# A change to a kernel

A Trainium2 kernel in raw Bass. Each change is traced through the code before it is run; then its result is given, and at the end why.

## The inputs

The reference program's inputs, by name, type and shape:

~~~text
x: float32 [32, 112, 256]
ctx_768: float32 [32, 375, 192]
L0_xattn_Wq: float32 [256, 1024]
L0_xattn_Wkv: float32 [192, 2048]
L0_xattn_Wproj: float32 [1024, 256]
L0_xattn_bproj: float32 [256]
L0_ffn_gate_w: float32 [256, 8]
L0_ffn_gate_up_w: float32 [8, 256, 1024]
L0_ffn_down_w: float32 [8, 512, 256]
~~~

## The kernel

This version passes the check below. Parts that the changes do not touch are left out, as marked.

~~~python
from contextlib import ExitStack
import numpy as np
import concourse.bass as bass
from concourse import mybir
from concourse.alu_op_type import AluOpType as ALU
F32 = mybir.dt.float32
F32R = mybir.dt.float32r
BF16 = mybir.dt.bfloat16
I32 = mybir.dt.int32
U32 = mybir.dt.uint32
ACT = mybir.ActivationFunctionType
AX = mybir.AxisListType
B, LQ, C = 32, 112, 256
LKV, CTX = 375, 192
H, DK = 16, 64
HD = H * DK
P = 128
NP = B // 2
KT, KR = 3, LKV // 3
LKE = LKV + 1
NJ = HD // P
HB = H // 2
HP = H // 2
HALF = HP // 2
NS = 4
CT = CTX - P
EPS = 1e-5
SCALE = DK ** -0.5
E, FF = 8, 512
TOK = B * LQ
CAP = TOK // P * P
assert CAP == TOK
STRIDE = CAP + P
NT = (2 * TOK + E * (P - 1)) // P
assert NT % 4 == 3
IDLE = NT - 2 * TOK // P
FJ = FF // P
W = C + 2
def ahead(odd, s):
    first = [("K", 2 * s), ("V", ((0, 2), (1, 0), (1, 2))[s]) if s < 3 else ("K", 7)]
    if odd:
        second = [("K", 2 * s + 1), ("q", s)] if s < 3 else [("q", s)]
    else:
        second = [("K", 2 * s + 1), ("q", HALF + s)] if s < 3 else [("xT", 0)]
    third = {0: [], 1: [("V", (1, 1))], 2: [("V", (0, 0))], 3: [("V", (0, 1))]}[s]
    if not odd:
        third = {2: [("q", 7)], 3: [("xT", 1)]}.get(s, []) + third
    return [(odd, s, part, kind, a) for part, items in enumerate((first, second, third)) for kind, a in items]
PAIR = [it for odd in (0, 1) for s in range(NS) for it in ahead(odd, s)]
assert len(PAIR) % 2 == 0 and [it[3] for it in PAIR[-2:]] == ["q", "V"]
START = [(1, -1, 0, kind, a) for kind, a in (
    ("xT", 0), ("xT", 1), ("K", 0), ("K", 1), ("K", 2), ("K", 3), ("q", 0), ("q", 1), ("V", (0, 0)),
    ("K", 4), ("K", 5), ("q", 2), ("K", 6), ("K", 7), ("q", 3), ("V", (0, 1)))]
assert len(START) % 2 == 0
LAST = [it for it in PAIR if it[3] != "xT" and not (it[0] and (it[3] in "Kq" or it[4] in ((0, 0), (0, 1))))]
def n_split(items):
    return sum(it[3] != "V" for it in items)
class Ahead:
    def __init__(self, i):
        self.items = START if i is None else LAST if isinstance(i, int) and i == NP - 1 else PAIR
        k = 0 if i is None else i
        base = 0 if i is None else 1
        self.first = i is None
# ... lines 64 to 66 left out
        self.bank0 = base * len(START) % 2
    def at(self, odd, step):
        return [[k for k, it in enumerate(self.items) if it[:3] == (odd, step, part)] for part in range(3)]
    def find(self, odd, kind, a):
        return [k for k, it in enumerate(self.items) if (it[0], it[3], it[4]) == (odd, kind, a)][0]
    def bank(self, k):
        return (self.bank0 + k) % 2
    def made(self, k):
        return self.n0 + k + 1
    def split(self, k):
        return self.split0 + n_split(self.items[:k + 1])
    def values(self, k):
        return self.v0 + k + 1 - n_split(self.items[:k + 1])
    def split_in_pair_before(self, odd, kind, a):
        k = [n for n, it in enumerate(PAIR) if (it[0], it[3], it[4]) == (odd, kind, a)][0]
        return self.split0 - n_split(PAIR[k + 1:])
def known(v):
    return isinstance(v, int)
def there(v, end):
    return not known(v) or 0 <= v < end
def over_pairs(eng, body, first=1, end=NP - 1, tail=True):
    for i in range(first):
        body(i)
# ... lines 90 to 93 left out
    if tail:
        body(NP)
def over_tiles(eng, body):
    body(0)
    with eng.Fori(1, NT // 4) as i:
        body(i)
    body(NT // 4)
def dram_at(t, b):
    return t[b] if known(b) else t[bass.ds(b, 1)].rearrange("o q c -> (o q) c")
def attention_and_experts(nc, x, ctx_in, Wq, Wkv, Wproj, bproj, gate_w, gate_up_w, down_w, out):
    tokens = out[0:TOK, :].rearrange("(b q) c -> b q c", q=LQ)
    bins = nc.dram_tensor("bins", [E * STRIDE + IDLE * P, W], F32).ap()
    with ExitStack() as stack:
        base = (nc.sbuf_base + 63) // 64 * 64
        size = (nc.sbuf_usable_end - base) // 64 * 64 - 64
        stack.enter_context(nc.sbuf_tensor("arena", [P, size // 4], F32))
        place = {"at": base + 64}
        def sb(name, shape, dt):
            bytes_ = int(np.prod(shape[1:])) * (2 if dt == BF16 else 4)
            t = nc.alloc_sbuf_tensor_at(name, shape, dt, offset=place["at"])
            place["at"] += (bytes_ + 31) // 32 * 32
            assert place["at"] <= base + size, name
            return t
        def sem(name):
            return stack.enter_context(nc.semaphore(name))
        ident = sb("ident", [P, P], F32)
        before = sb("before", [LQ, LQ], BF16)
        ones = sb("ones", [LQ, P], BF16)
        iota_e = sb("iota_e", [P, E], F32)
        le_mask = sb("le_mask", [P, E, E], F32)
# ... lines 124 to 126 left out
        tile_row = sb("tile_row", [P, NT], I32)
        tile_expert = sb("tile_expert", [P, NT + 5], I32)
        dest = sb("dest", [LQ, 2], F32)
        dest_now = sb("dest_now", [P, 4], I32)
        share_now = sb("share_now", [P, 4], F32)
        wgu_at = place["at"]
        raw = sb("raw", [P, 2, 2 * 2 * FF], F32)
        shared_from = place["at"]
        WqH = sb("WqH", [P, 2, HD], F32R)
        WqL = sb("WqL", [P, 2, HD], F32R)
        WkH, WkL, WkT, WkU = (sb(f"Wk{n}", [P, HD], F32R) for n in "HLTU")
        WvH, WvL, WvT, WvU = (sb(f"Wv{n}", [P, HD], F32R) for n in "HLTU")
        K_h = sb("K_h", [P, NJ, LKE], F32R)
        K_l = sb("K_l", [P, NJ, LKE], F32R)
        q_h = sb("q_h", [P, NJ, 2 * LQ], F32R)
        q_l = sb("q_l", [P, NJ, 2 * LQ], F32R)
        V = sb("V", [KR, KT, HD], F32)
        prob = sb("prob", [LQ, 4, LKV], F32)
        probT = sb("probT", [KR, 4, KT * LQ], F32)
        x_sb = sb("x_sb", [LQ, 2, C], F32)
        expert_bytes = 2 * 2 * 2 * FF * 4
        assert place["at"] <= shared_from + (E - 1) * expert_bytes
        place["at"] = shared_from + (E - 1) * expert_bytes
        WpH = sb("WpH", [P, NJ, C], F32R)
        WpL = sb("WpL", [P, NJ, C], F32R)
        gw = sb("gw", [P, 2, E], F32)
        bias = sb("bias", [LQ, C], F32)
        neg_max = sb("neg_max", [LQ, 4], F32)
        row_sum = sb("row_sum", [LQ, 2, HB], F32)
        inv_sum = sb("inv_sum", [LQ, HB], F32)
        inv_wide = sb("inv_wide", [LQ, HB * DK], F32)
# ... lines 158 to 191 left out
        y_sb = sb("y_sb", [P, 2, 2, LKV], F32)
# ... lines 193 to 218 left out
        t_tc = sb("t_tc", [P, NT, E], F32)
        e_of = sb("e_of", [P, NT], F32)
        prev = sb("prev", [P, NT], F32)
        within = sb("within", [P, NT], F32)
        banks = [stack.enter_context(nc.psum_tensor(f"bank{k}", [P, 512], F32)) for k in range(8)]
        S_ps, A_ps, O_ps, C_ps = banks[0:4], banks[4:6], banks[6], banks[7]
        gate_ps, up_ps, hT_ps, hidT_ps = banks[0:2], banks[2:4], banks[4], banks[5]
        down_ps = banks[6:8]
        raw_in = [sem(f"raw_in{k}") for k in range(2)]
        small_in = sem("small_in")
        consts = sem("consts")
        passed = sem("passed")
        w_hi, w_lo = sem("w_hi"), sem("w_lo")
        wp_done = sem("wp_done")
        y_in = [sem(f"y_in{k}") for k in range(2)]
# ... lines 234 to 236 left out
        made = sem("made")
        hi_done, lo_done = sem("hi_done"), sem("lo_done")
        v_done = sem("v_done")
# ... lines 240 to 271 left out
        y_store = [sem("y_store0"), sem("y_store1")]
        N_CONSTS = 18
        N_PLAN = 13
        block = stack.enter_context(nc.Block())
        def load_expert(eng, e):
            eng.dma_start(Wgu[:, e, 1].bitcast(F32), gate_up_w[e].rearrange("(k p) n -> p k n", p=P)).then_inc(wgu_raw[e], 16)
        @block.sync
        def _(sp):
            assert shared_from == wgu_at + 4 * 2 * 2 * 2 * FF
            def load_y(b, slot):
                cols = ctx_in[b:b + 1] if known(b) else ctx_in[bass.ds(b, 1)]
                cols = cols.rearrange("o c n -> (o c) n")
                sp.dma_start(y_sb[:, slot, 0, :], cols[0:P]).then_inc(y_in[slot], 16)
                sp.dma_start(y_sb[0:CT, slot, 1, :], cols[P:CTX]).then_inc(y_in[slot], 16)
                sp.dma_start(y_sb[CT:P, slot, 1, :], cols[P:CTX]).then_inc(y_in[slot], 16)
            def load_x(pair):
                rows = x[bass.ds(2 * pair, 2)] if not known(pair) else x[2 * pair:2 * pair + 2]
                sp.dma_start(x_sb[:], rows.rearrange("b q c -> q b c")).then_inc(x_in, 16)
            blocks = bins[0:E * STRIDE, :].rearrange("(e n p) w -> n p e w", e=E, p=P)
            def prefill(k, slot):
                rows = blocks[k:k + 1] if known(k) else blocks[bass.ds(k, 1)]
                sp.dma_start(rows.rearrange("o p e w -> (o p) e w"),
                             pad_rows[:].unsqueeze(1).to_broadcast([P, E, W])).then_inc(prefilled[slot], 16)
            sp.sem_inc(x2_out[1], 16)
            load_y(0, 0)
            sp.dma_start(raw[:, 0, :], Wkv[0:P, :]).then_inc(raw_in[0], 16)
            load_x(0)
            sp.dma_start(raw[0:CT, 1, :], Wkv[P:CTX, :]).then_inc(raw_in[1], 16)
            sp.dma_start(raw[CT:P, 1, :], Wkv[P:CTX, :]).then_inc(raw_in[1], 16)
            load_y(1, 1)
            sp.dma_start(gw[:], gate_w.rearrange("(k p) e -> p k e", p=P)).then_inc(small_in, 16)
            sp.dma_start(bias[:], bproj.rearrange("(o c) -> o c", o=1).to_broadcast([LQ, C])).then_inc(small_in, 16)
            sp.wait_ge(w_lo, 3)
            sp.dma_start(raw[:, 0, :], Wq.rearrange("(k p) n -> p k n", p=P)).then_inc(raw_in[0], 16)
            sp.wait_ge(w_lo, 4)
            sp.dma_start(raw[:, 1, :], Wproj.rearrange("(k p) n -> p k n", p=P)).then_inc(raw_in[1], 16)
            sp.wait_ge(y_lo, 1)
            sp.wait_ge(yB_lo, 1)
            load_y(2, 0)
            sp.wait_ge(xn_done, 2)
            load_x(1)
            sp.wait_ge(y_lo, 2)
# ... lines 314 to 317 left out
                         pad_rows[:].unsqueeze(1).to_broadcast([P, IDLE, W])).then_inc(idle_out, 16)
            for k in range(2):
                prefill(k, k)
            def pair(i):
                a = Ahead(i)
                if known(i) and i == NP - 2:
                    sp.wait_ge(w_lo, 5)
                    sp.wait_ge(wp_done, 2)
                    load_expert(sp, 0)
                    sp.dma_start(Wd[:, 0:early].rearrange("p e k n -> p (e k) n"),
                                 down_w[0:early].rearrange("e (k p) n -> p (e k) n", p=P)).then_inc(wd_early, 16)
                for odd in (0, 1):
                    b = 2 * i + odd
                    if there(b, B):
                        if not known(b) or b >= 2:
                            sp.wait_ge(xb_done, b - 1)
                        sp.dma_start(x_res[:, odd, :], dram_at(x, b)).then_inc(xres_in[odd], 16)
                    if known(i) and i == NP - 1 and odd:
                        sp.wait_ge(made, a.made(a.find(0, "q", 7)))
                        load_expert(sp, 1)
                        sp.wait_ge(made, a.made(a.find(0, "K", HP - 1)))
                        load_expert(sp, 2)
                    if there(b - 1, B):
                        sp.wait_ge(x2_done, b)
                        sp.dma_start(dram_at(tokens, b - 1), x2[:, 1 - odd, :]).then_inc(x2_out[1 - odd], 16)
                    if not known(i) or i + 2 < NP:
                        sp.wait_ge(y_lo, b + 3)
                        sp.wait_ge(yB_lo, b + 3)
                        load_y(b + 4, odd)
                    if odd and (not known(i) or i + 2 < NP):
                        sp.wait_ge(xn_done, 2 * (i + 2))
                        load_x(i + 2)
                    if known(i) and i == NP - 1 and odd:
                        sp.wait_ge(made, a.n0 + len(a.items))
                        load_expert(sp, 3)
                        sp.dma_start(Wd[:, early:E].rearrange("p e k n -> p (e k) n"),
                                     down_w[early:E].rearrange("e (k p) n -> p (e k) n", p=P)).then_inc(wd_in, 16)
                    if there(b + 2, STRIDE // P):
                        sp.wait_ge(prefilled[odd], 16 * (i + 1))
                        prefill(b + 2, odd)
# ... lines 358 to 366 left out
            def load_rows(t, slot):
                r = sp.value_load(tile_row[0:1, t:t + 1] if known(t) else tile_row[0:1, bass.ds(t, 1)],
                                  min_val=0, max_val=E * STRIDE + (IDLE - 1) * P)
                sp.dma_start(h_in[:, slot, :], bins[bass.ds(r, P), :]).then_inc(h_in_ld[slot], 16)
# ... lines 371 to 384 left out
        def _(pool):
# ... lines 386 to 412 left out
            def norm_x(pair):
                pool.wait_ge(ag1, 2 * pair + 2)
                pool.sem_inc(passed, 1)
                pool.tensor_scalar(std1[:, :, 0], mv1[:, :, 1], EPS, None, ALU.add).then_inc(eps1, 1)
                pool.wait_ge(eps1, pair + 1)
                pool.tensor_tensor(std1[:, :, 1], std1[:, :, 0], minus_half[:, 0:2], ALU.pow).then_inc(rs1, 1)
                if not known(pair) or pair > 0:
                    a = Ahead(pair - 2 if not known(pair) or pair > 1 else None)
                    pool.wait_ge(made, a.made(a.find(int(a.first), "xT", 1)))
                pool.wait_ge(rs1, pair + 1)
                pool.sem_inc(passed, 1)
                for r in range(2):
                    pool.tensor_scalar(xn[:, r, :], x_sb[:, r, :], mv1[:, r, 0:1], std1[:, r, 1:2],
                                       ALU.subtract, ALU.mult).then_inc(xn_done, 1)
            norm_x(0)
            wp_hi, wp_lo = (t[:].rearrange("p k n -> p (k n)") for t in (WpH, WpL))
            pool.wait_ge(raw_in[1], 48)
            pool.tensor_copy(wp_hi, raw[:, 1, :]).then_inc(wp_done, 1)
            pool.wait_ge(wp_done, 1)
            pool.tensor_tensor(wp_lo, raw[:, 1, :], wp_hi.bitcast(F32), ALU.subtract).then_inc(wp_done, 1)
            def scatter(b, slot, blocks_before):
                pool.wait_ge(row_done, b + 1)
                pool.wait_ge(hn_twin, b + 1)
                pool.wait_ge(kept, 2 * b + 2)
                even, odd = ((b + 2) // 2, (b + 1) // 2) if known(b) else blocks_before
                pool.wait_ge(prefilled[0], 16 * (min(even, 15) if known(b) else even))
                if not known(b) or b >= 1:
                    pool.wait_ge(prefilled[1], 16 * (min(odd, 14) if known(b) else odd))
                pool.sem_inc(passed, 1)
                for k in range(2):
                    pool.indirect_dma_start(bins, bass.IndirectOffsetOnAxis(ap=bin_row[:, slot, k:k + 1], axis=0),
                                            hn[:, slot, k, :], None).then_inc(scattered[slot], 16)
            def lo_of_expert(e):
                pool.tensor_tensor(Wgu[:, e, 1], Wgu[:, e, 1].bitcast(F32), Wgu[:, e, 0].bitcast(F32),
                                   ALU.subtract).then_inc(wgu_ready, 1)
            def split_expert(e):
                pool.wait_ge(wgu_raw[e], 16)
# ... lines 450 to 452 left out
            def split_O(n, half, b):
# ... lines 454 to 458 left out
                lo = OT_l[:, HALF * half:HALF * half + HALF, :].rearrange("p j q -> p (j q)")
                pool.tensor_copy(hi, O_now[:]).then_inc(OT_hi, 1)
                pool.wait_ge(OT_hi, n + 1)
                pool.tensor_tensor(lo, O_now[:], hi.bitcast(F32), ALU.subtract).then_inc(OT_lo, 1)
            def split_y(b, slot, free):
                pool.wait_ge(y_in[slot], 48 * (b // 2 + 1) if known(b) else 48 * free[0])
                if known(b) and b == 1:
                    pool.wait_ge(y_lo, 1)
# ... lines 467 to 475 left out
            def pair(i):
                a = Ahead(i) if there(i, NP) else None
                for odd in (0, 1):
                    b = 2 * i + odd
                    if there(b - 1, B):
                        split_O(2 * b - 1, 1, b - 1)
                    if there(b, B):
                        pool.wait_ge(xres_in[odd], 16 * (i + 1))
                        if known(b) and b == 0:
                            pool.wait_ge(small_in, 32)
                        if not known(b) or b >= 2:
                            pool.wait_ge(x2_done, b - 1)
                        pool.tensor_tensor(x_bias[:, odd, :], x_res[:, odd, :], bias[:], ALU.add).then_inc(xb_done, 1)
                    if known(i) and i == NP - 1 and odd:
                        split_expert(1)
                    if there(b - 1, B):
                        pool.wait_ge(ag2, b)
                        pool.sem_inc(passed, 1)
                        pool.tensor_scalar(std2[:, 0:1], mv2[:, 1:2], EPS, None, ALU.add).then_inc(eps2, 1)
                        pool.wait_ge(eps2, b)
                        pool.tensor_tensor(std2[:, 1:2], std2[:, 0:1], minus_half[:, 0:1], ALU.pow).then_inc(rs2, 1)
                        if not known(b) or b >= 3:
                            pool.wait_ge(scattered[1 - odd], 32 * (i - 1 + odd))
                        pool.wait_ge(rs2, b)
                        pool.sem_inc(passed, 1)
                        for k, signal in enumerate((hn_done, hn_twin)):
                            pool.tensor_scalar(hn[:, 1 - odd, k, 0:C], x2[:, 1 - odd, :], mv2[:, 0:1], std2[:, 1:2],
                                               ALU.subtract, ALU.mult).then_inc(signal, 1)
                    if there(b - 2, B):
                        scatter(b - 2, odd, (i, i - 1 + odd))
                    if known(i) and i == NP - 1 and odd:
                        split_expert(2)
                    if there(b, B):
                        split_O(2 * b, 0, b)
                    if there(b, B) and (not known(i) or i + 1 < NP):
                        split_y(b + 2, odd, (i + 2, a.made(a.find(odd, "V", (1, 2)))))
                    if not odd and (not known(i) or i + 1 < NP):
                        norm_x(i + 1)
                    if known(i) and i == NP - 1 and not odd:
                        split_expert(0)
# ... lines 516 to 518 left out
            def four_tiles(i):
                for k in range(4):
                    t = 4 * i + k
                    if there(t - 1, NT):
# ... lines 523 to 527 left out
                        pool.indirect_dma_start(
                            out, bass.IndirectOffsetOnAxis(ap=dest_now[:, (k + 3) % 4:(k + 3) % 4 + 1], axis=0),
                            y_out[:, (k + 1) % 2, :], None, compute_op=ALU.add).then_inc(y_store[(k + 1) % 2], 16)
            over_tiles(pool, four_tiles)
        @block.scalar
        def _(act):
            def hi_of_weight(dst, slot, cols, loads, scale=1.0):
                act.wait_ge(raw_in[slot], 16 * loads)
                nc.scalar.mul(dst, raw[:, slot, cols], scale).then_inc(w_hi, 1)
            def evacuate(a, k):
                odd, step, part, kind, arg = a.items[k]
                src = A_ps[a.bank(k)]
                act.wait_ge(made, a.made(k))
                if kind == "V":
                    half, t = arg
                    nc.scalar.copy(V[:, t, half * 512:half * 512 + 512], src[0:KR, :]).then_inc(v_done, 1)
                elif kind == "K":
                    nc.scalar.copy(K_h[:, arg, :], src[:, 0:LKE]).then_inc(hi_done, 1)
                elif kind == "q":
                    nc.scalar.copy(q_h[:, arg, :], src[:, 0:2 * LQ]).then_inc(hi_done, 1)
                else:
                    nc.scalar.copy(xT_h[:, :, arg * LQ:arg * LQ + LQ],
                                   src[:, 0:2 * LQ].rearrange("p (k q) -> p k q", k=2)).then_inc(hi_done, 1)
            def hi_of_experts(first, end):
                for e in range(first, end):
                    act.wait_ge(wgu_raw[e], 16)
                    nc.scalar.copy(Wgu[:, e, 0], Wgu[:, e, 1].bitcast(F32)).then_inc(wgu_hi, 1)
            a = Ahead(None)
            act.wait_ge(y_in[0], 48)
            nc.scalar.copy(yA_h[:, 0, 0:LKV], y_sb[:, 0, 0, :]).then_inc(y_hi, 1)
            nc.scalar.copy(yB[:, 0, 0:LKV], y_sb[:, 0, 1, :]).then_inc(y_hi, 1)
            k_cols, v_cols = slice(0, HD), slice(HD, 2 * HD)
            hi_of_weight(WkH[:], 0, k_cols, 1)
            hi_of_weight(WkT[:], 1, k_cols, 2)
            hi_of_weight(WvH[:], 0, v_cols, 1)
            hi_of_weight(WvT[:], 1, v_cols, 2)
            evacuate(a, 0)
            evacuate(a, 1)
            hi_of_weight(WqH[:].rearrange("p k n -> p (k n)"), 0, slice(0, 2 * HD), 2, SCALE)
            for k in range(2, len(a.items)):
                evacuate(a, k)
            def weights_of(b, s, j):
                head = 4 * s + j
                act.wait_ge(max_done, H * b + head + 1)
                nc.scalar.activation(prob[:, j, :], S_ps[j][0:LQ, 0:LKV], ACT.Exp, bias=neg_max[:, j:j + 1],
                                     accum_out=row_sum[:, head // HB, head % HB:head % HB + 1]).then_inc(exp_done, 1)
            def turned(b, s, j):
                act.wait_ge(probT_made, H * b + 4 * s + j + 1)
                nc.scalar.copy(probT[:, j, :], S_ps[j][0:KR, 0:KT * LQ]).then_inc(probT_second, 1)
            def copy_inverses(n):
                act.wait_ge(inv_turned, n + 1)
                if not known(n) or n >= 1:
                    act.wait_ge(O_done, n)
                nc.scalar.copy(inv_rows[:], C_ps[:, 0:HALF * LQ]).then_inc(inv_out, 1)
            def pair(i):
                a = Ahead(i) if there(i, NP) else None
                for odd in (0, 1):
                    b = 2 * i + odd
                    for s in range(NS):
                        first, second, third = a.at(odd, s) if a else ([], [], [])
                        if there(b, B):
                            weights_of(b, s, 0)
                            weights_of(b, s, 1)
                        for k in first[:1]:
                            evacuate(a, k)
                        if there(b, B):
                            weights_of(b, s, 2)
                        for k in first[1:]:
                            evacuate(a, k)
                        if there(b, B):
                            weights_of(b, s, 3)
                        if s == 3 and there(b - 1, B):
                            act.wait_ge(top_neg, b)
                            nc.scalar.activation(gates[:], C_ps[0:LQ, 0:E], ACT.Exp,
                                                 bias=neg_top[:, 0:1]).then_inc(gates_done, 1)
                        for k in second:
                            evacuate(a, k)
                        if there(b, B):
                            turned(b, s, 2)
                            turned(b, s, 3)
                        for k in third:
                            evacuate(a, k)
                        if s % 2 and there(b, B):
                            copy_inverses(2 * b + s // 2)
                        if known(i) and i == NP - 1 and odd and s == NS - 1:
                            act.wait_ge(scores_made, B * H)
                            for e in (4, 5):
                                load_expert(act, e)
                        if known(i) and i == NP and not odd and s == 0:
                            act.wait_ge(pv_made, B * NS)
                            for e in (6, 7):
                                load_expert(act, e)
                            hi_of_experts(3, 5)
# ... lines 621 to 628 left out
            def hi_of_rows(t, slot):
                act.wait_ge(hT_made, t + 1)
                nc.scalar.copy(hT_h[:, slot].rearrange("p k n -> p (k n)"), hT_ps[:, 0:2 * P]).then_inc(hT_hi, 1)
            hi_of_rows(0, 0)
            hi_of_experts(6, E)
            def four_tiles(i):
                for k in range(4):
                    t = 4 * i + k
                    if there(t, NT):
                        act.wait_ge(gate_made, t + 1)
                        if not known(t) or t >= 1:
                            act.wait_ge(hid_done, t)
                        nc.scalar.activation(silu[:], gate_ps[k % 2][:], ACT.Silu).then_inc(silu_done, 1)
                    if there(t + 1, NT):
                        hi_of_rows(t + 1, (k + 1) % 2)
                    if there(t - 1, NT):
                        act.wait_ge(down_made, t)
                        if not known(t) or t >= 3:
                            act.wait_ge(y_store[(k + 1) % 2], 16 * (2 * i + (k - 1) // 2))
                        act.wait_ge(dest_done, t)
                        nc.scalar.mul(y_out[:, (k + 1) % 2, :], down_ps[(k + 1) % 2][:, 0:C],
                                      share_now[:, (k + 3) % 4:(k + 3) % 4 + 1]).then_inc(y_done, 1)
            over_tiles(act, four_tiles)
        @block.vector
        def _(dve):
            def norm_x(pair):
                dve.wait_ge(x_in, 16 * (pair + 1))
                if not known(pair) or pair > 0:
                    dve.wait_ge(xn_done, 2 * pair)
                for r in range(2):
                    nc.vector.bn_stats(stat1[:, r, :], x_sb[:, r, :]).then_inc(st1, 1)
                for r in range(2):
                    dve.wait_ge(st1, 2 * pair + 1 + r)
                    dve.sem_inc(passed, 1)
                    nc.vector.bn_aggr(mv1[:, r, :], stat1[:, r, :]).then_inc(ag1, 1)
            def low_part(a, k):
                odd, step, part, kind, arg = a.items[k]
                if kind == "V":
                    return
                src = A_ps[a.bank(k)]
                dve.wait_ge(hi_done, a.split(k))
                if kind == "K":
                    lo, ps, hi = K_l[:, arg, :], src[:, 0:LKE], K_h[:, arg, :]
                elif kind == "q":
                    lo, ps, hi = q_l[:, arg, :], src[:, 0:2 * LQ], q_h[:, arg, :]
                else:
                    lo, hi = xT_l[:, :, arg * LQ:arg * LQ + LQ], xT_h[:, :, arg * LQ:arg * LQ + LQ]
                    ps = src[:, 0:2 * LQ].rearrange("p (k q) -> p k q", k=2)
                nc.vector.tensor_tensor(lo, ps, hi.bitcast(F32), ALU.subtract).then_inc(lo_done, 1)
            def split_context(b, slot):
                dve.wait_ge(y_hi, 2 * b + 2)
                nc.vector.tensor_tensor(yB[CT:P, slot, 0:LKV], y_sb[CT:P, slot, 1, :], yB[CT:P, slot, 0:LKV].bitcast(F32),
                                        ALU.subtract).then_inc(yB_lo, 1)
            a = Ahead(None)
            dve.wait_ge(y_hi, 1)
            nc.vector.tensor_tensor(yA_l[:, 0, 0:LKV], y_sb[:, 0, 0, :], yA_h[:, 0, 0:LKV].bitcast(F32),
                                    ALU.subtract).then_inc(y_lo, 1)
            split_context(0, 0)
            norm_x(0)
            dve.wait_ge(w_hi, 1)
            nc.vector.tensor_tensor(WkL[:], raw[:, 0, 0:HD], WkH[:].bitcast(F32), ALU.subtract).then_inc(w_lo, 1)
            dve.wait_ge(w_hi, 2)
            nc.vector.tensor_tensor(WkU[:], raw[:, 1, 0:HD], WkT[:].bitcast(F32), ALU.subtract).then_inc(w_lo, 1)
            dve.wait_ge(w_hi, 3)
            nc.vector.tensor_tensor(WvL[:], raw[:, 0, HD:2 * HD], WvH[:].bitcast(F32), ALU.subtract).then_inc(w_lo, 1)
            dve.wait_ge(w_hi, 4)
            nc.vector.tensor_tensor(WvU[:], raw[:, 1, HD:2 * HD], WvT[:].bitcast(F32), ALU.subtract).then_inc(w_lo, 1)
            low_part(a, 0)
            low_part(a, 1)
            dve.wait_ge(w_hi, 5)
            nc.vector.scalar_tensor_tensor(WqL[:].rearrange("p k n -> p (k n)"), raw[:, 0, :], SCALE,
                                           WqH[:].rearrange("p k n -> p (k n)").bitcast(F32),
                                           ALU.mult, ALU.subtract).then_inc(w_lo, 1)
            for k in range(2, len(a.items)):
                low_part(a, k)
            split_context(1, 1)
            def invert_sums(n, half):
                dve.wait_ge(exp_done, HB * n + HB)
                if not known(n) or n >= 1:
                    dve.wait_ge(inv_turned, n)
                nc.vector.reciprocal(inv_sum[:], row_sum[:, half, :]).then_inc(inv_small, 1)
                dve.wait_ge(inv_small, n + 1)
                nc.vector.tensor_copy(inv_wide[:].rearrange("p (h d) -> p h d", h=HB),
                                      inv_sum[:].unsqueeze(2).to_broadcast([LQ, HB, DK])).then_inc(inv_done, 1)
# ... lines 713 to 773 left out
            def most(b, s, j):
                dve.wait_ge(scores_made, H * b + 4 * s + j + 1)
                nc.vector.tensor_reduce(neg_max[:, j:j + 1], S_ps[j][0:LQ, 0:LKV],
                                        AX.X, ALU.max, negate=True).then_inc(max_done, 1)
            def turned(b, s, j):
                dve.wait_ge(probT_made, H * b + 4 * s + j + 1)
                nc.vector.tensor_copy(probT[:, j, :], S_ps[j][0:KR, 0:KT * LQ]).then_inc(probT_first, 1)
# ... lines 781 to 879 left out
        def _(pe):
            mm = nc.tensor.matmul
            def split_product(dst, pairs):
                todo = [(w, m) for wh, wl, mh, ml in pairs for w, m in ((wh, mh), (wh, ml), (wl, mh))]
                for n, (w, m) in enumerate(todo):
                    last = mm(dst, w, m, start=n == 0, stop=n == len(todo) - 1)
                return last
            def make(a, k, pair):
                odd, step, part, kind, arg = a.items[k]
                dst = A_ps[a.bank(k)]
                if not a.first or k >= 2:
                    if k >= 2:
                        if a.items[k - 2][3] == "V":
                            pe.wait_ge(v_done, a.values(k - 2))
                        else:
                            pe.wait_ge(lo_done, a.split(k - 2))
                    elif k == 1:
                        pe.wait_ge(v_done, a.v0)
                    else:
                        pe.wait_ge(lo_done, a.split0)
                slot = 1 - odd
                if kind == "xT":
                    pe.wait_ge(xn_done, 2 * (0 if a.first else pair + 1) + arg + 1)
                    for t in range(2):
                        last = nc.tensor.transpose(dst[:, t * LQ:t * LQ + LQ], xn[:, arg, t * P:t * P + P],
                                                   ident[0:LQ, 0:LQ])
                elif kind == "K":
                    if arg == 0:
                        pe.wait_ge(y_lo, 1 if a.first else 2 * pair + odd + 2)
                        pe.wait_ge(yB_lo, 1 if a.first else 2 * pair + odd + 2)
                    c = slice(arg * P, arg * P + P)
                    last = product_ctx(dst[:, 0:LKE], (WkH, WkL, WkT, WkU), c, slot, slice(0, LKE), True)
                elif kind == "q":
                    if arg == 0:
                        pe.wait_ge(lo_done, a.split(a.find(1 if a.first else 0, "xT", 1)))
                        if a.first:
                            pe.wait_ge(w_lo, 5)
                    c = slice(arg * P, arg * P + P)
                    last = split_product(dst[:, 0:2 * LQ], [(WqH[:, t, c], WqL[:, t, c], xT_h[:, t, :], xT_l[:, t, :])
                                                            for t in range(2)])
                else:
                    half, t = arg
                    if arg not in ((0, 0), (0, 1)):
                        slot = odd
                    if a.first:
                        pe.wait_ge(w_lo, 4)
                    c = slice(half * 512, half * 512 + 512)
                    last = product_ctx(dst[0:KR, :], (WvH, WvL, WvT, WvU), c, slot, slice(t * KR, t * KR + KR), False)
                last.then_inc(made, 1)
            def product_ctx(dst, weights, c, slot, rows, weights_stay):
                high, low, tail, tail_low = (w[:, c] for w in weights)
                todo = [(high, yA_h[:, slot, rows]), (high, yA_l[:, slot, rows]), (low, yA_h[:, slot, rows]),
                        (tail, yB[:, slot, rows]), (tail_low, yB[:, slot, rows])]
                for n, (w, y) in enumerate(todo):
                    last = mm(dst, w if weights_stay else y, y if weights_stay else w,
                              start=n == 0, stop=n == len(todo) - 1)
                return last
            pe.wait_ge(consts, N_CONSTS)
            a = Ahead(None)
            for k in range(len(a.items)):
                if k == 2:
                    pe.wait_ge(w_lo, 2)
                make(a, k, None)
            def scores(a, odd, s):
                if odd:
                    pe.wait_ge(lo_done, a.split(a.find(0, "K", 2 * s + 1)))
                elif s < 2:
                    pe.wait_ge(lo_done, a.split_in_pair_before(1, "q", 2 * s + 1))
                else:
                    pe.wait_ge(lo_done, a.split(a.find(0, "q", 2 * s + 1)))
                q = slice(odd * LQ, odd * LQ + LQ)
                todo = [(q_h, K_h), (q_h, K_l), (q_l, K_h)]
                for k in range(2):
                    p = 2 * s + k
                    for n, (w, m) in enumerate(todo):
                        for r in range(2):
                            rows = slice(r * DK, r * DK + DK)
                            last = mm(S_ps[2 * k + r][0:LQ, 0:LKE], w[rows, p, q], m[rows, p, :],
                                      start=n == 0, stop=n == len(todo) - 1)
                            if n == len(todo) - 1:
                                last.then_inc(scores_made, 1)
# ... lines 961 to 967 left out
            def weigh(a, odd, s, b):
                if s == 0:
                    if not known(b) or b >= 1:
                        pe.wait_ge(O_done, 2 * b)
                    pe.wait_ge(v_done, a.values(a.find(odd, "V", (0, KT - 1))))
                if s == 2:
                    pe.wait_ge(O_done, 2 * b + 1)
                    pe.wait_ge(v_done, a.values(a.find(odd, "V", (1, KT - 1))))
                for k in range(2):
                    p = 2 * s + k
# ... lines 978 to 991 left out
            def project(b):
# ... lines 993 to 996 left out
                split_product(C_ps[0:LQ, 0:C], [(OT_h[:, j, :], OT_l[:, j, :], WpH[:, j, :], WpL[:, j, :])
                                                for j in range(NJ)]).then_inc(proj_made, 1)
            def count(b):
                pe.wait_ge(chosen_done, b + 1)
# ... lines 1001 to 1023 left out
            def pair(i):
                a = Ahead(i) if there(i, NP) else None
                for odd in (0, 1):
                    b = 2 * i + odd
                    for s in range(NS):
                        first, second, third = a.at(odd, s) if a else ([], [], [])
                        if there(b, B):
                            scores(a, odd, s)
                        for k in first[:1]:
                            make(a, k, i)
                        if s == 1 and there(b - 2, B):
                            count(b - 2)
                        if s == 3 and there(b - 1, B):
                            gate_logits(b - 1)
# ... lines 1038 to 1124 left out
_INS = ["x", "ctx_768", "L0_xattn_Wq", "L0_xattn_Wkv", "L0_xattn_Wproj", "L0_xattn_bproj",
        "L0_ffn_gate_w", "L0_ffn_gate_up_w", "L0_ffn_down_w"]
def kernel(**inputs):
# ... lines 1128 to 1131 left out
    for name in _INS:
        a = np.ascontiguousarray(inputs[name] if name != "ctx_768" else np.swapaxes(inputs[name], 1, 2))
        arrays[f"in_{name}"] = a
        args.append(nc.dram_tensor(f"in_{name}", a.shape, mybir.dt.from_np(a.dtype), kind="ExternalInput").ap())
    out = nc.dram_tensor("out", (TOK + P, C), F32, kind="ExternalOutput").ap()
# ... lines 1137 to 1140 left out
~~~

## The check

Each version is built for the chip and then run in the instruction-level simulator with its race detector on. The run must end, and the outputs must be finite and agree with the reference within bounds. A version can fail by a data race, a semaphore race, a deadlock, NaN or inf, wrong values, a read of memory that it has not written, or a refusal by the build. The simulator fills memory that was never written with NaN and refuses most reads of bytes that still belong to an earlier tile.

## Change 1, to the kernel above

~~~diff
--- before.py
+++ after.py
@@ -49,8 +49,9 @@
 PAIR = [it for odd in (0, 1) for s in range(NS) for it in ahead(odd, s)]
 assert len(PAIR) % 2 == 0 and [it[3] for it in PAIR[-2:]] == ["q", "V"]
 START = [(1, -1, 0, kind, a) for kind, a in (
-    ("xT", 0), ("xT", 1), ("K", 0), ("K", 1), ("K", 2), ("K", 3), ("q", 0), ("q", 1), ("V", (0, 0)),
-    ("K", 4), ("K", 5), ("q", 2), ("K", 6), ("K", 7), ("q", 3), ("V", (0, 1)))]
+    ("K", 0), ("xT", 0), ("xT", 1), ("K", 1), ("K", 2), ("K", 3), ("q", 0), ("q", 1),
+    ("K", 4), ("K", 5), ("q", 2), ("K", 6), ("K", 7), ("V", (0, 0)), ("q", 3), ("V", (0, 1)))]
+START_BANKS = [k % 6 for k in range(len(START) - 2)] + [0, 1]
 assert len(START) % 2 == 0
 LAST = [it for it in PAIR if it[3] != "xT" and not (it[0] and (it[3] in "Kq" or it[4] in ((0, 0), (0, 1))))]
 def n_split(items):
@@ -70,7 +71,9 @@
     def find(self, odd, kind, a):
         return [k for k, it in enumerate(self.items) if (it[0], it[3], it[4]) == (odd, kind, a)][0]
     def bank(self, k):
-        return (self.bank0 + k) % 2
+        return START_BANKS[k] if self.first else (self.bank0 + k) % 2
+    def bank_before(self, k):
+        return max([n for n in range(k) if self.bank(n) == self.bank(k)], default=None)
     def made(self, k):
         return self.n0 + k + 1
     def split(self, k):
@@ -114,6 +117,9 @@
             place["at"] += (bytes_ + 31) // 32 * 32
             assert place["at"] <= base + size, name
             return t
+        def split_in_place(name, shape):
+            whole = nc.alloc_sbuf_tensor_at(name + "_whole", shape, F32, offset=place["at"])
+            return sb(name, shape, F32R), whole
         def sem(name):
             return stack.enter_context(nc.semaphore(name))
         ident = sb("ident", [P, P], F32)
@@ -130,12 +136,14 @@
         dest_now = sb("dest_now", [P, 4], I32)
         share_now = sb("share_now", [P, 4], F32)
         wgu_at = place["at"]
-        raw = sb("raw", [P, 2, 2 * 2 * FF], F32)
+        place["at"] += 2 * 2 * 2 * FF * 4
         shared_from = place["at"]
         WqH = sb("WqH", [P, 2, HD], F32R)
-        WqL = sb("WqL", [P, 2, HD], F32R)
-        WkH, WkL, WkT, WkU = (sb(f"Wk{n}", [P, HD], F32R) for n in "HLTU")
-        WvH, WvL, WvT, WvU = (sb(f"Wv{n}", [P, HD], F32R) for n in "HLTU")
+        WqL, wq = split_in_place("WqL", [P, 2, HD])
+        WkH, WkT = (sb(f"Wk{n}", [P, HD], F32R) for n in "HT")
+        (WkL, wk), (WkU, wk_tail) = (split_in_place(f"Wk{n}", [P, HD]) for n in "LU")
+        WvH, WvT = (sb(f"Wv{n}", [P, HD], F32R) for n in "HT")
+        (WvL, wv), (WvU, wv_tail) = (split_in_place(f"Wv{n}", [P, HD]) for n in "LU")
         K_h = sb("K_h", [P, NJ, LKE], F32R)
         K_l = sb("K_l", [P, NJ, LKE], F32R)
         q_h = sb("q_h", [P, NJ, 2 * LQ], F32R)
@@ -148,7 +156,7 @@
         assert place["at"] <= shared_from + (E - 1) * expert_bytes
         place["at"] = shared_from + (E - 1) * expert_bytes
         WpH = sb("WpH", [P, NJ, C], F32R)
-        WpL = sb("WpL", [P, NJ, C], F32R)
+        WpL, wp = split_in_place("WpL", [P, NJ, C])
         gw = sb("gw", [P, 2, E], F32)
         bias = sb("bias", [LQ, C], F32)
         neg_max = sb("neg_max", [LQ, 4], F32)
@@ -222,9 +230,10 @@
         within = sb("within", [P, NT], F32)
         banks = [stack.enter_context(nc.psum_tensor(f"bank{k}", [P, 512], F32)) for k in range(8)]
         S_ps, A_ps, O_ps, C_ps = banks[0:4], banks[4:6], banks[6], banks[7]
+        START_ps = A_ps + S_ps
         gate_ps, up_ps, hT_ps, hidT_ps = banks[0:2], banks[2:4], banks[4], banks[5]
         down_ps = banks[6:8]
-        raw_in = [sem(f"raw_in{k}") for k in range(2)]
+        wk_in, wk_tail_in, wv_in, wv_tail_in, wq_in, wp_in = (sem(f"{n}_in") for n in ("wk", "wk_tail", "wv", "wv_tail", "wq", "wp"))
         small_in = sem("small_in")
         consts = sem("consts")
         passed = sem("passed")
@@ -275,15 +284,24 @@
         block = stack.enter_context(nc.Block())
         def load_expert(eng, e):
             eng.dma_start(Wgu[:, e, 1].bitcast(F32), gate_up_w[e].rearrange("(k p) n -> p k n", p=P)).then_inc(wgu_raw[e], 16)
+        def context(b):
+            cols = ctx_in[b:b + 1] if known(b) else ctx_in[bass.ds(b, 1)]
+            return cols.rearrange("o c n -> (o c) n")
+        def load_context(eng, b, slot):
+            eng.dma_start(y_sb[:, slot, 0, :], context(b)[0:P]).then_inc(y_in[slot], 16)
+        def load_context_tail(eng, b, slot):
+            eng.dma_start(y_sb[0:CT, slot, 1, :], context(b)[P:CTX]).then_inc(y_in[slot], 16)
+            eng.dma_start(y_sb[CT:P, slot, 1, :], context(b)[P:CTX]).then_inc(y_in[slot], 16)
+        def load_tail(eng, w, cols, landed):
+            eng.dma_start(w[0:CT, :], Wkv[P:CTX, cols]).then_inc(landed, 16)
+            eng.dma_start(w[CT:P, :], Wkv[P:CTX, cols]).then_inc(landed, 16)
+        k_cols, v_cols = slice(0, HD), slice(HD, 2 * HD)
         @block.sync
         def _(sp):
             assert shared_from == wgu_at + 4 * 2 * 2 * 2 * FF
             def load_y(b, slot):
-                cols = ctx_in[b:b + 1] if known(b) else ctx_in[bass.ds(b, 1)]
-                cols = cols.rearrange("o c n -> (o c) n")
-                sp.dma_start(y_sb[:, slot, 0, :], cols[0:P]).then_inc(y_in[slot], 16)
-                sp.dma_start(y_sb[0:CT, slot, 1, :], cols[P:CTX]).then_inc(y_in[slot], 16)
-                sp.dma_start(y_sb[CT:P, slot, 1, :], cols[P:CTX]).then_inc(y_in[slot], 16)
+                load_context(sp, b, slot)
+                load_context_tail(sp, b, slot)
             def load_x(pair):
                 rows = x[bass.ds(2 * pair, 2)] if not known(pair) else x[2 * pair:2 * pair + 2]
                 sp.dma_start(x_sb[:], rows.rearrange("b q c -> q b c")).then_inc(x_in, 16)
@@ -293,18 +311,15 @@
                 sp.dma_start(rows.rearrange("o p e w -> (o p) e w"),
                              pad_rows[:].unsqueeze(1).to_broadcast([P, E, W])).then_inc(prefilled[slot], 16)
             sp.sem_inc(x2_out[1], 16)
-            load_y(0, 0)
-            sp.dma_start(raw[:, 0, :], Wkv[0:P, :]).then_inc(raw_in[0], 16)
+            load_context(sp, 0, 0)
+            sp.dma_start(wk[:], Wkv[0:P, k_cols]).then_inc(wk_in, 16)
             load_x(0)
-            sp.dma_start(raw[0:CT, 1, :], Wkv[P:CTX, :]).then_inc(raw_in[1], 16)
-            sp.dma_start(raw[CT:P, 1, :], Wkv[P:CTX, :]).then_inc(raw_in[1], 16)
+            sp.dma_start(wq[:], Wq.rearrange("(k p) n -> p k n", p=P)).then_inc(wq_in, 16)
+            sp.dma_start(wv[:], Wkv[0:P, v_cols]).then_inc(wv_in, 16)
             load_y(1, 1)
+            sp.dma_start(wp[:], Wproj.rearrange("(k p) n -> p k n", p=P)).then_inc(wp_in, 16)
             sp.dma_start(gw[:], gate_w.rearrange("(k p) e -> p k e", p=P)).then_inc(small_in, 16)
             sp.dma_start(bias[:], bproj.rearrange("(o c) -> o c", o=1).to_broadcast([LQ, C])).then_inc(small_in, 16)
-            sp.wait_ge(w_lo, 3)
-            sp.dma_start(raw[:, 0, :], Wq.rearrange("(k p) n -> p k n", p=P)).then_inc(raw_in[0], 16)
-            sp.wait_ge(w_lo, 4)
-            sp.dma_start(raw[:, 1, :], Wproj.rearrange("(k p) n -> p k n", p=P)).then_inc(raw_in[1], 16)
             sp.wait_ge(y_lo, 1)
             sp.wait_ge(yB_lo, 1)
             load_y(2, 0)
@@ -321,8 +336,6 @@
             def pair(i):
                 a = Ahead(i)
                 if known(i) and i == NP - 2:
-                    sp.wait_ge(w_lo, 5)
-                    sp.wait_ge(wp_done, 2)
                     load_expert(sp, 0)
                     sp.dma_start(Wd[:, 0:early].rearrange("p e k n -> p (e k) n"),
                                  down_w[0:early].rearrange("e (k p) n -> p (e k) n", p=P)).then_inc(wd_early, 16)
@@ -426,10 +439,10 @@
                                        ALU.subtract, ALU.mult).then_inc(xn_done, 1)
             norm_x(0)
             wp_hi, wp_lo = (t[:].rearrange("p k n -> p (k n)") for t in (WpH, WpL))
-            pool.wait_ge(raw_in[1], 48)
-            pool.tensor_copy(wp_hi, raw[:, 1, :]).then_inc(wp_done, 1)
+            pool.wait_ge(wp_in, 16)
+            pool.tensor_copy(wp_hi, wp[:].rearrange("p k n -> p (k n)")).then_inc(wp_done, 1)
             pool.wait_ge(wp_done, 1)
-            pool.tensor_tensor(wp_lo, raw[:, 1, :], wp_hi.bitcast(F32), ALU.subtract).then_inc(wp_done, 1)
+            pool.tensor_tensor(wp_lo, wp[:].rearrange("p k n -> p (k n)"), wp_hi.bitcast(F32), ALU.subtract).then_inc(wp_done, 1)
             def scatter(b, slot, blocks_before):
                 pool.wait_ge(row_done, b + 1)
                 pool.wait_ge(hn_twin, b + 1)
@@ -531,12 +544,11 @@
             over_tiles(pool, four_tiles)
         @block.scalar
         def _(act):
-            def hi_of_weight(dst, slot, cols, loads, scale=1.0):
-                act.wait_ge(raw_in[slot], 16 * loads)
-                nc.scalar.mul(dst, raw[:, slot, cols], scale).then_inc(w_hi, 1)
+            def hi_of_weight(hi, whole, scale=1.0):
+                nc.scalar.mul(hi, whole, scale).then_inc(w_hi, 1)
             def evacuate(a, k):
                 odd, step, part, kind, arg = a.items[k]
-                src = A_ps[a.bank(k)]
+                src = START_ps[a.bank(k)]
                 act.wait_ge(made, a.made(k))
                 if kind == "V":
                     half, t = arg
@@ -553,18 +565,25 @@
                     act.wait_ge(wgu_raw[e], 16)
                     nc.scalar.copy(Wgu[:, e, 0], Wgu[:, e, 1].bitcast(F32)).then_inc(wgu_hi, 1)
             a = Ahead(None)
+            load_context_tail(act, 0, 0)
+            load_tail(act, wk_tail, k_cols, wk_tail_in)
+            load_tail(act, wv_tail, v_cols, wv_tail_in)
             act.wait_ge(y_in[0], 48)
             nc.scalar.copy(yA_h[:, 0, 0:LKV], y_sb[:, 0, 0, :]).then_inc(y_hi, 1)
             nc.scalar.copy(yB[:, 0, 0:LKV], y_sb[:, 0, 1, :]).then_inc(y_hi, 1)
-            k_cols, v_cols = slice(0, HD), slice(HD, 2 * HD)
-            hi_of_weight(WkH[:], 0, k_cols, 1)
-            hi_of_weight(WkT[:], 1, k_cols, 2)
-            hi_of_weight(WvH[:], 0, v_cols, 1)
-            hi_of_weight(WvT[:], 1, v_cols, 2)
-            evacuate(a, 0)
-            evacuate(a, 1)
-            hi_of_weight(WqH[:].rearrange("p k n -> p (k n)"), 0, slice(0, 2 * HD), 2, SCALE)
-            for k in range(2, len(a.items)):
+            act.wait_ge(wk_in, 16)
+            hi_of_weight(WkH[:], wk[:])
+            act.wait_ge(wk_tail_in, 32)
+            hi_of_weight(WkT[:], wk_tail[:])
+            act.wait_ge(wq_in, 16)
+            hi_of_weight(WqH[:].rearrange("p k n -> p (k n)"), wq[:].rearrange("p k n -> p (k n)"), SCALE)
+            for k in range(a.find(1, "K", 4)):
+                evacuate(a, k)
+            act.wait_ge(wv_in, 16)
+            hi_of_weight(WvH[:], wv[:])
+            act.wait_ge(wv_tail_in, 32)
+            hi_of_weight(WvT[:], wv_tail[:])
+            for k in range(a.find(1, "K", 4), len(a.items)):
                 evacuate(a, k)
             def weights_of(b, s, j):
                 head = 4 * s + j
@@ -665,7 +684,7 @@
                 odd, step, part, kind, arg = a.items[k]
                 if kind == "V":
                     return
-                src = A_ps[a.bank(k)]
+                src = START_ps[a.bank(k)]
                 dve.wait_ge(hi_done, a.split(k))
                 if kind == "K":
                     lo, ps, hi = K_l[:, arg, :], src[:, 0:LKE], K_h[:, arg, :]
@@ -685,21 +704,22 @@
                                     ALU.subtract).then_inc(y_lo, 1)
             split_context(0, 0)
             norm_x(0)
-            dve.wait_ge(w_hi, 1)
-            nc.vector.tensor_tensor(WkL[:], raw[:, 0, 0:HD], WkH[:].bitcast(F32), ALU.subtract).then_inc(w_lo, 1)
-            dve.wait_ge(w_hi, 2)
-            nc.vector.tensor_tensor(WkU[:], raw[:, 1, 0:HD], WkT[:].bitcast(F32), ALU.subtract).then_inc(w_lo, 1)
+            def low_of_weight(n, lo, whole, hi):
+                dve.wait_ge(w_hi, n)
+                nc.vector.tensor_tensor(lo, whole, hi.bitcast(F32), ALU.subtract).then_inc(w_lo, 1)
+            low_of_weight(1, WkL[:], wk[:], WkH[:])
+            low_of_weight(2, WkU[:], wk_tail[:], WkT[:])
+            for k in range(a.find(1, "K", 1)):
+                low_part(a, k)
+            wq_hi, wq_lo, wq_all = (t[:].rearrange("p k n -> p (k n)") for t in (WqH, WqL, wq))
             dve.wait_ge(w_hi, 3)
-            nc.vector.tensor_tensor(WvL[:], raw[:, 0, HD:2 * HD], WvH[:].bitcast(F32), ALU.subtract).then_inc(w_lo, 1)
-            dve.wait_ge(w_hi, 4)
-            nc.vector.tensor_tensor(WvU[:], raw[:, 1, HD:2 * HD], WvT[:].bitcast(F32), ALU.subtract).then_inc(w_lo, 1)
-            low_part(a, 0)
-            low_part(a, 1)
-            dve.wait_ge(w_hi, 5)
-            nc.vector.scalar_tensor_tensor(WqL[:].rearrange("p k n -> p (k n)"), raw[:, 0, :], SCALE,
-                                           WqH[:].rearrange("p k n -> p (k n)").bitcast(F32),
+            nc.vector.scalar_tensor_tensor(wq_lo, wq_all, SCALE, wq_hi.bitcast(F32),
                                            ALU.mult, ALU.subtract).then_inc(w_lo, 1)
-            for k in range(2, len(a.items)):
+            for k in range(a.find(1, "K", 1), a.find(1, "K", 4)):
+                low_part(a, k)
+            low_of_weight(4, WvL[:], wv[:], WvH[:])
+            low_of_weight(5, WvU[:], wv_tail[:], WvT[:])
+            for k in range(a.find(1, "K", 4), len(a.items)):
                 low_part(a, k)
             split_context(1, 1)
             def invert_sums(n, half):
@@ -886,13 +906,14 @@
                 return last
             def make(a, k, pair):
                 odd, step, part, kind, arg = a.items[k]
-                dst = A_ps[a.bank(k)]
-                if not a.first or k >= 2:
-                    if k >= 2:
-                        if a.items[k - 2][3] == "V":
-                            pe.wait_ge(v_done, a.values(k - 2))
+                dst = START_ps[a.bank(k)]
+                same = a.bank_before(k)
+                if not a.first or same is not None:
+                    if same is not None:
+                        if a.items[same][3] == "V":
+                            pe.wait_ge(v_done, a.values(same))
                         else:
-                            pe.wait_ge(lo_done, a.split(k - 2))
+                            pe.wait_ge(lo_done, a.split(same))
                     elif k == 1:
                         pe.wait_ge(v_done, a.v0)
                     else:
@@ -913,7 +934,7 @@
                     if arg == 0:
                         pe.wait_ge(lo_done, a.split(a.find(1 if a.first else 0, "xT", 1)))
                         if a.first:
-                            pe.wait_ge(w_lo, 5)
+                            pe.wait_ge(w_lo, 3)
                     c = slice(arg * P, arg * P + P)
                     last = split_product(dst[:, 0:2 * LQ], [(WqH[:, t, c], WqL[:, t, c], xT_h[:, t, :], xT_l[:, t, :])
                                                             for t in range(2)])
@@ -922,7 +943,7 @@
                     if arg not in ((0, 0), (0, 1)):
                         slot = odd
                     if a.first:
-                        pe.wait_ge(w_lo, 4)
+                        pe.wait_ge(w_lo, 5)
                     c = slice(half * 512, half * 512 + 512)
                     last = product_ctx(dst[0:KR, :], (WvH, WvL, WvT, WvU), c, slot, slice(t * KR, t * KR + KR), False)
                 last.then_inc(made, 1)
@@ -937,16 +958,19 @@
             pe.wait_ge(consts, N_CONSTS)
             a = Ahead(None)
             for k in range(len(a.items)):
-                if k == 2:
+                if k == 0:
                     pe.wait_ge(w_lo, 2)
                 make(a, k, None)
-            def scores(a, odd, s):
+            def scores(a, odd, s, b):
                 if odd:
                     pe.wait_ge(lo_done, a.split(a.find(0, "K", 2 * s + 1)))
                 elif s < 2:
                     pe.wait_ge(lo_done, a.split_in_pair_before(1, "q", 2 * s + 1))
                 else:
                     pe.wait_ge(lo_done, a.split(a.find(0, "q", 2 * s + 1)))
+                if known(b) and b == 0 and s == 0:
+                    start = Ahead(None)
+                    pe.wait_ge(lo_done, start.split(start.find(1, "K", 6)))
                 q = slice(odd * LQ, odd * LQ + LQ)
                 todo = [(q_h, K_h), (q_h, K_l), (q_l, K_h)]
                 for k in range(2):
@@ -1028,7 +1052,7 @@
                     for s in range(NS):
                         first, second, third = a.at(odd, s) if a else ([], [], [])
                         if there(b, B):
-                            scores(a, odd, s)
+                            scores(a, odd, s, b)
                         for k in first[:1]:
                             make(a, k, i)
                         if s == 1 and there(b - 2, B):
~~~

### Trace

1. Hunks in order.
 - `START` is reordered to K0, xT0, xT1, K1, K2, K3, q0, q1, K4, K5, q2, K6, K7, V(0,0), q3, V(0,1). `START_BANKS` is added.
 - `bank` uses it for the start, and `bank_before` is new.
 - `split_in_place` lays a F32 view over each low-part tensor. `raw` becomes a bare gap of 2*2*2*FF*4 bytes. The views are wq, wk, wk_tail, wv, wv_tail and wp.
 - `START_ps = A_ps + S_ps`. Six load semaphores replace `raw_in`.
 - The load helpers move outward, and the tails of context 0, Wk and Wv are issued from ACT. SP loses its `w_lo` waits and the `wp_done` wait.
 - Pool splits `wp` in place. ACT and DVE reorder the weight work.
 - PE's reuse waits and `w_lo` numbers change, and `scores` gains a wait at b=0, s=0.

2. Banks of the start. `START_BANKS` is 0,1,2,3,4,5,0,1,2,3,4,5,0,1 and then 0,1, which is sixteen entries. Indices 0 and 1 are physical banks 4 and 5; indices 2..5 are physical banks 0..3. Reuse by hand:
 - k=6 follows 0 and waits `lo_done` 1; k=7 follows 1; k=8 follows 2; k=11 follows 5.
 - k=12 follows 6, and k=13 follows 7.
 - k=14 follows 12 (K7) and waits 13.
 - k=15 follows 13 (V00) and waits `v_done` 14-13 = 1.

 DVE's `low_part` waits for `hi_done`, so `lo_done` also covers ACT's read. The PSUM rule is one engine per bank and quadrant at a time. PE, ACT and DVE reach each item in a chain, so the rule is kept.

3. Handover to pair 0. `bank0` is 16 % 2 = 0. For k=0 `same` is None, so PE waits `lo_done` `split0` = 14, which covers q3, the last item in bank 0. For k=1 it waits `v_done` `v0` = 2, which covers V(0,1) in bank 1. Middle trips: `bank_before(k)` is k-2, the former distance. LAST alternates likewise. In a symbolic trip the compared banks remain Python integers.

4. Can the first scores write S banks still being read? S_ps[0..3] were last used by k=8 (K4), 9 (K5), 10 (q2) and 11 (K6). The added wait is `start.split(start.find(1, "K", 6))` with index 11. Twelve items without a V give 12. DVE completes `low_part` 8..11 for that count. Bank 0 to bank 3 are therefore free, and the wait sits before the matmuls.

5. Are the score operands ready? At s=0, `split_in_pair_before(1, "q", 1)` is 14 minus the later splits K4, K5, q2, K6, K7, q3, so 8. The eighth new split is q1, and K0, K1 and q0 come earlier. At s=1 the count is 14, which includes q2 and q3. Moving V(0,0) does not disturb this, since V is not a split. Values for pair 0 start at 2 either way.

6. Weight counts.
 - ACT increments `w_hi` for WkH, WkT, WqH, WvH, WvT, as 1 to 5. DVE waits 1, 2, then 3 for Wq, then 4, 5.
 - `w_lo` follows the same numbering. PE waits 2 before k=0, 3 at q0 and 5 at V. Each value belongs to the right tensor.
 - q0 also waits for the xT1 split, which is 3.

7. Is there a cycle?
 - ACT evacuates 0..7 before Wv, and DVE lows 0..2 before WqL, 3..7 before WvL.
 - PE items 0..5 need no Wq. q0 at k=6 needs `w_lo` 3, which needs only items 0..2 made and WqH.
 - Items 6 and 7 then pass, followed by WvH and WvT. Items 8..12 need no Wv; V00 at 13 needs `w_lo` 5, which comes after DVE's item 7.
 - xT0 needs `xn_done` 1, from Pool's first `norm_x`, from DVE's `norm_x(0)`. That comes before any DVE wait on PE. No cycle remains.

8. In-place splitting. The whole and low views share one offset, because `nc.alloc_sbuf_tensor_at` reads `place["at"]` before `sb` moves it. For wk: SP's DMA gives `wk_in` 16, ACT reads it and increments `w_hi`, DVE reads wk and writes WkL at the same addresses, and PE reads after `w_lo`. The overlap is exact and stepwise, not the partial one that the Trainium skill's VectorE perf modes page warns of. `wq` has SCALE applied in both parts. Tails wait for 32, the full total of two 16-count DMAs. `wp` is copied by Pool, waited at `wp_done` 1, then subtracted on the same partitions.

9. Space and expert aliasing. The gap of 16384 bytes equals `raw`, so `shared_from == wgu_at + 4*2*2*2*FF` holds and no total moves. Expert 0 occupies that gap, which no printed START code now touches, so its dropped waits guarded only `raw` as far as printed. Wd's placement is left out. Expert 1 covers WqH and WqL and still waits for `made` of the last even q7; PE's `w_lo` waits carry the earlier writers with it.

10. The tails of context 0 now come from ACT. `y_in[0]` receives 16 from SP and 32 from ACT, and ACT waits for the full 48. The DMA page warns about partial counts; this is the total. The next increments come from `load_y(2, 0)`, after `y_lo` 1 and `yB_lo` 1. Those require ACT's wait and both copies, so neither the semaphore nor y_sb slot 0 is open.

11. A lost order: Pool formerly reached `split_y` for b=1 through `raw_in[1]` 48, hence after `w_lo` 4. Can it now raise `y_hi` early and satisfy DVE's wait for 2 in `split_context(0, 0)`? Pool's visible wait is `y_lo` 1, which alone would not order that. But Pool's earlier `norm_x(0)` waits `ag1` 2, and DVE issues those aggregates after passing `y_hi` 2. That closes it. The inner lines of `split_y` are left out.

12. Other moved waits. `norm_x(1)` finds xT1 at index 2 and waits `made` 3, after both transposes. `load_x(1)` keeps `xn_done` 2. `pad_rows` preparation and any wait for it lie in left-out lines; SP still waits `y_lo` 2 before them. Four extra semaphores result; the full count cannot be formed.

13. Legality. Six START banks hold at most 512 columns each: K 376, q 224, V 512. ACT-issued DMAs are plain F32 copies, allowed on that queue. `hi_of_weight` shapes match, at HD for K and V and 2*HD for Wq. `k_cols` is defined in the outer scope before its uses.

14. Weighing. No printed line yields a fault. The riskiest new access is the first scores' write into banks the start has borrowed, closed by the `lo_done` 12 wait. Next is Pool's early `y_hi`, closed by `ag1` 2. The remaining risk is in left-out code that may have leaned on the removed waits. The forecast is a pass.

Verdict before the run: it passes the check (chance of passing: 87 in 100).

### Result

The version passed the check. It also gave the right result on a Trainium2 chip.

## Why change 1 passed

A near version failed with a data race:

~~~text
RaceCondition: Single-core race (core 0)
READ(WvT_68) without proper synchronization with prior op WRITE(Wgu_131) that updates wgu_raw2 to 16, but this READ only waited on wgu_raw2 >= 0. The prior op is SDMA packets on HWDGE queue of SP (qSPDynamicHW) engines 0,1,2,3,4,5,6,7,8,9,10,11,12,13,14,15 (#211 on engine 0).
Prior Instruction I-335 :  SP DMACopy wait:S[made]>=603 out=[dt.float32@Wgu_131_set+10240:[[32768, 128], [1024, 2], [1, 1024]]] in=[dt.float32@in_L0_ffn_gate_up_w_set+524288:[[1024, 128], [131072, 2], [1, 1024]]] queue=qSPDynamicHW mode=Copy oob_is_err=True cce_op=AluOpType.bypass single_packet=False ant_dge_precooked=True  update:S[wgu_raw2]+=16
[cut]
~~~

From that version to this one:

~~~diff
--- before.py
+++ after.py
@@ -141,7 +141,8 @@
         WqH = sb("WqH", [P, 2, HD], F32R)
         WqL, wq = split_in_place("WqL", [P, 2, HD])
-        WkH, WvH, WkT, WvT = (sb(f"W{n}", [P, HD], F32R) for n in ("kH", "vH", "kT", "vT"))
-        (WkL, wk), (WvL, wv), (WkU, wk_tail), (WvU, wv_tail) = (
-            split_in_place(f"W{n}", [P, HD]) for n in ("kL", "vL", "kU", "vU"))
+        WkH, WkT = (sb(f"Wk{n}", [P, HD], F32R) for n in "HT")
+        (WkL, wk), (WkU, wk_tail) = (split_in_place(f"Wk{n}", [P, HD]) for n in "LU")
+        WvH, WvT = (sb(f"Wv{n}", [P, HD], F32R) for n in "HT")
+        (WvL, wv), (WvU, wv_tail) = (split_in_place(f"Wv{n}", [P, HD]) for n in "LU")
         K_h = sb("K_h", [P, NJ, LKE], F32R)
         K_l = sb("K_l", [P, NJ, LKE], F32R)
~~~

Reordering the weight tensors was the delicate part, because experts 1 to 3 are later loaded over them. An expert takes 16384 bytes. Past `shared_from`, WqH and WqL fill bytes 0 to 16383, under expert 1. The lines `WkH, WkT` and `(WkL, wk), (WkU, wk_tail)` put all four K tensors in 16384 to 32767, under expert 2, and the four V tensors follow under expert 3.

`load_expert(sp, 2)` waits only for the last even K7. That is 16 + 15·38 + 17 = 603, the `S[made]>=603` of the message. Five V items of `LAST` come later, and `product_ctx` still reads Wv for them. Expert 3 waits for `a.n0 + len(a.items)`, 608, which covers them.

The near version laid out kH, vH, kT, vT. WvT then sat at 28672 to 32767. The message's write at `+10240` is expert 2's second half, bytes 24576 to 32767 past `shared_from`, which covers WvT. The reader is likely a PE matmul of a later V item; the message names only `READ(WvT_68)`. The deciding rule comes from the code: each expert's wait must cover the last reader of every tensor under it. The message confirms the missing order.

The trace in hindsight. The forecast was right. Steps 2 to 8 recount correctly, and steps 4 and 11 close real risks: `lo_done` 12 before the borrowed S banks, and `ag1` 2 before Pool's next split.

The gap is in step 9. It placed experts 0 and 1 but never laid experts 2 and 3 over the reordered Wk and Wv tensors, which is where the near version broke. The result settles that doubt.

Steps 9, 11 and 12 rested partly on left-out lines: the placement of Wd, the inside of `split_y`, and the preparation of `pad_rows`. The passing run shows no race there in the simulator, and the chip run gave the right result.

To carry over. When a change reorders tensors in an arena that later loads reuse, lay each load's byte range over the new order and check that its wait covers the last reader of every tensor inside. A total that has not moved proves nothing about this.
